# A change to a kernel

A Trainium2 kernel in raw Bass. Each change is traced through the code before it is run; then its result is given, and at the end why.

## The reference

~~~python
import numpy as np
import jax
import jax.numpy as jnp
def _softmax(x, axis=-1):
    return jax.nn.softmax(x, axis=axis)
def _gelu(x):
    return jax.nn.gelu(x, approximate=True)
def _silu(x):
    return jax.nn.silu(x)
def _sigmoid(x):
    return jax.nn.sigmoid(x)
def _layernorm(x, axis=-1, eps=1e-05):
    m = jnp.mean(x, axis=axis, keepdims=True)
    v = jnp.var(x, axis=axis, keepdims=True)
    return (x - m) / jnp.sqrt(v + eps)
def _scatter_add(tgt, idx, src, axis=0):
    return tgt.at[idx].add(src)
def _segment_sum(src, seg, n):
    return jax.ops.segment_sum(src, seg, n)
kernel_name = 'mk_gnn_ffn_d1_gnn_r8_256db6'
def setup_inputs(seed: int=0):
    np.random.seed(seed)
    _w = jnp.asarray
    def _rec_inputs():
        import jax
        import jax.numpy as jnp
        _gk = jax.random.key(seed)
        x = -8.776e-05 + 1 * jax.random.normal(jax.random.fold_in(_gk, 1), (2500, 256), jnp.float32)
        src = jax.random.randint(jax.random.fold_in(_gk, 2), (80000,), 0, 2500, jnp.int32)
        dst = jax.random.randint(jax.random.fold_in(_gk, 3), (80000,), 0, 2500, jnp.int32)
        _o = jnp.argsort(dst, stable=True)
        src = src[_o]
        dst = dst[_o]
        return (x, src, dst)
    x, src, dst = _rec_inputs()
    def _L0_gnn_setup():
        import jax, jax.numpy as jnp
        import numpy as np
        N = 2500
        E = 80000
        F_IN = 256
        H = 4
        F_OUT = 64
        NEG_SLOPE = 0.2
        key = jax.random.key(seed)
        k = jax.random.split(key, 6)
        x = jax.random.normal(k[0], (N, F_IN), jnp.float32)
        edge_src = jax.random.randint(k[1], (E,), 0, N, jnp.int32)
        edge_dst = jax.random.randint(k[2], (E,), 0, N, jnp.int32)
        W = jax.random.normal(k[3], (H, F_IN, F_OUT), jnp.float32) * (1.0 / np.sqrt(F_IN))
        a_src = jax.random.normal(k[4], (H, F_OUT), jnp.float32) * 0.1
        a_dst = jax.random.normal(k[5], (H, F_OUT), jnp.float32) * 0.1
        return {'x': x, 'edge_src': edge_src, 'edge_dst': edge_dst, 'W': W, 'a_src': a_src, 'a_dst': a_dst}
    _L0_gnn_all = _L0_gnn_setup()
    _L0_gnn_in = {k: v for k, v in _L0_gnn_all.items() if k in ('W', 'a_src', 'a_dst')}
    del _L0_gnn_all
    def _L0_ffn_setup():
        import jax, jax.numpy as jnp
        import numpy as np
        E = 8
        K = 2
        D = 256
        H = 512
        DOUT = 256
        EPS = 1e-05
        key = jax.random.key(seed)
        ks = jax.random.split(key, 9)
        s = 0.02
        return {'x': jax.random.normal(ks[0], (4, 1024, D), jnp.float32), 'gamma': 1.0 + 0.05 * jax.random.normal(ks[1], (D,), jnp.float32), 'beta': 0.05 * jax.random.normal(ks[2], (D,), jnp.float32), 'Wr': 0.01 * jax.random.normal(ks[3], (D, E), jnp.float32), 'br': jnp.zeros((E,), jnp.float32), 'W1': s * jax.random.normal(ks[4], (E, D, H), jnp.float32), 'b1': s * jax.random.normal(ks[5], (E, H), jnp.float32), 'W2': s * jax.random.normal(ks[6], (E, H, DOUT), jnp.float32), 'b2': s * jax.random.normal(ks[7], (E, DOUT), jnp.float32)}
    _L0_ffn_all = _L0_ffn_setup()
    _L0_ffn_in = {k: v for k, v in _L0_ffn_all.items() if k in ('gamma', 'beta', 'Wr', 'br', 'W1', 'b1', 'W2', 'b2')}
    del _L0_ffn_all
    return {'x': x, 'src': src, 'dst': dst, 'L0_gnn_W': _L0_gnn_in['W'], 'L0_gnn_a_src': _L0_gnn_in['a_src'], 'L0_gnn_a_dst': _L0_gnn_in['a_dst'], 'L0_ffn_gamma': _L0_ffn_in['gamma'], 'L0_ffn_beta': _L0_ffn_in['beta'], 'L0_ffn_Wr': _L0_ffn_in['Wr'], 'L0_ffn_br': _L0_ffn_in['br'], 'L0_ffn_W1': _L0_ffn_in['W1'], 'L0_ffn_b1': _L0_ffn_in['b1'], 'L0_ffn_W2': _L0_ffn_in['W2'], 'L0_ffn_b2': _L0_ffn_in['b2']}
def reference(x, src, dst, L0_gnn_W, L0_gnn_a_src, L0_gnn_a_dst, L0_ffn_gamma, L0_ffn_beta, L0_ffn_Wr, L0_ffn_br, L0_ffn_W1, L0_ffn_b1, L0_ffn_W2, L0_ffn_b2):
    import jax
    import jax.numpy as jnp
    def _L0_gnn_ref(x, edge_src, edge_dst, W, a_src, a_dst):
        import jax, jax.numpy as jnp
        import numpy as np
        N = 2500
        E = 80000
        F_IN = 256
        H = 4
        F_OUT = 64
        NEG_SLOPE = 0.2
        h = jnp.einsum('nf,hfo->nho', x, W)
        e_s = jnp.einsum('nho,ho->nh', h, a_src)
        e_d = jnp.einsum('nho,ho->nh', h, a_dst)
        scores = jax.nn.leaky_relu(e_s[edge_src] + e_d[edge_dst], NEG_SLOPE)
        m = jax.ops.segment_max(scores, edge_dst, num_segments=N)
        m = jnp.where(jnp.isfinite(m), m, 0.0)
        ex = jnp.exp(scores - m[edge_dst])
        denom = jax.ops.segment_sum(ex, edge_dst, num_segments=N)
        alpha = ex / jnp.maximum(denom[edge_dst], 1e-09)
        msg = alpha[:, :, None] * h[edge_src]
        agg = jax.ops.segment_sum(msg, edge_dst, num_segments=N)
        return jax.nn.relu(agg).reshape(N, H * F_OUT)
    def _L0_ffn_ref(x, gamma, beta, Wr, br, W1, b1, W2, b2):
        import jax, jax.numpy as jnp
        import numpy as np
        E = 8
        K = 2
        D = 256
        H = 512
        DOUT = 256
        EPS = 1e-05
        mu = jnp.mean(x, axis=-1, keepdims=True)
        var = jnp.mean(jnp.square(x - mu), axis=-1, keepdims=True)
        xn = (x - mu) * jax.lax.rsqrt(var + EPS) * gamma + beta
        logits = jnp.einsum('bsd,de->bse', xn, Wr) + br
        top_vals, top_idx = jax.lax.top_k(logits, K)
        w = jax.nn.softmax(top_vals, axis=-1)
        w_full = jnp.einsum('bsk,bske->bse', w, jax.nn.one_hot(top_idx, E, dtype=w.dtype))
        y = jnp.zeros(x.shape[:-1] + (DOUT,), x.dtype)
        for e in range(E):
            h = jax.nn.gelu(jnp.einsum('bsd,dh->bsh', xn, W1[e]) + b1[e], approximate=False)
            y_e = jnp.einsum('bsh,hd->bsd', h, W2[e]) + b2[e]
            y = y + y_e * w_full[..., e, None]
        return y
    x = x + _L0_gnn_ref(_layernorm(x, axis=-1), src, dst, L0_gnn_W, L0_gnn_a_src, L0_gnn_a_dst)
    x = x + _L0_ffn_ref(_layernorm(x, axis=-1)[None], L0_ffn_gamma, L0_ffn_beta, L0_ffn_Wr, L0_ffn_br, L0_ffn_W1, L0_ffn_b1, L0_ffn_W2, L0_ffn_b2)[0]
    return x
_drawn_inputs = setup_inputs
def setup_inputs(seed=0):
    import zlib
    import numpy as np
    out = dict(_drawn_inputs(seed))
    spreads = {'L0_ffn_br': (0.0, 0.1)}
    factors = {'L0_ffn_gamma': 5.929, 'L0_ffn_beta': 4.756, 'L0_ffn_b1': 8.0, 'L0_ffn_b2': 4.279}
    for name, (base, spread) in spreads.items():
        noise = np.random.default_rng([zlib.crc32(name.encode()), seed]).standard_normal(out[name].shape)
        drawn = base * np.exp(spread * noise) if base else spread * noise
        out[name] = jnp.asarray(drawn.astype(out[name].dtype))
    for name, factor in factors.items():
        out[name] = (out[name] * factor).astype(out[name].dtype)
    return out
~~~

## The kernel

This version passes the check below. Parts that the changes do not touch are left out, as marked.

~~~python
import concourse.bass as bass
from concourse import mybir
from contextlib import ExitStack
class Chain:
    def __init__(self, eng, sem):
        self.eng, self.sem, self.done, self.trip, self.per_trip, self.base = eng, sem, 0, 0, 0, 0
    def link(self, ins):
        self.done += 1
        ins.then_inc(self.sem, 1)
        self.eng.wait_ge(self.sem, self.done + self.trip * self.per_trip)
    def enter(self, trip, per_trip):
        self.trip, self.per_trip, self.base = trip, per_trip, self.done
    def leave(self, trips):
        assert self.done - self.base == self.per_trip, (self.done - self.base, self.per_trip)
        self.done = self.base + trips * self.per_trip
        self.trip, self.per_trip = 0, 0
def gat_moe_kernel(nc, x, src, dst, gnn_w, a_src, a_dst, gamma, beta, wr, br, w1, b1, w2, b2, out):
    fp32, bf16, i32 = mybir.dt.float32, mybir.dt.bfloat16, mybir.dt.int32
    ALU = mybir.AluOpType
    ACT = mybir.ActivationFunctionType
    AX = mybir.AxisListType
    P = 128
    N, F = x.shape
    H, _, FO = gnn_w.shape
    HF = H * FO
    KF = F // P
    E = src.shape[0]
    TPR = 5
    RL = TPR * P
    Q = E // RL
    assert Q * RL == E and Q <= P
    NB = (N + P - 1) // P
    LASTB = N - (NB - 1) * P
    CHUNKS = E // P
    G = (CHUNKS + 2 * NB - 1) // 2
    NT = 2 * G
    PH = 32
    NPH = (NT + PH - 1) // PH
    TG = (NPH * PH + P - 1) // P
    TABT = TG * P
    RING = 128
    AHEAD = 80
    SUB = P // PH
    KINDS = 3
    BT = 8
    GB = BT // 2
    NBAT = NT // BT
    PB = PH // BT
    assert NT % BT == 0 and CHUNKS * P == E and RING % PH == 0 and H * PH == P
    MW = HF + H
    NE, _, HID = w1.shape
    FC = HID // P
    BS = P
    TOP = 2
    NBLK = (TOP * N + NE * (BS - 1)) // BS
    EG = (N + BS - 1) // BS
    BIG = 1e38
    EPS = 1e-5
    h_tab = nc.dram_tensor("h_tab", (NB * P, MW), fp32).ap()
    ed_tab = nc.dram_tensor("ed_tab", (TABT * P + NB * P, H), fp32).ap()
    ed_parts = ed_tab[0:TABT * P, :].rearrange("(t i r) h -> i t (r h)", i=SUB, r=PH)
    ds_tab = nc.dram_tensor("ds_tab", (CHUNKS, 2 * P), i32).ap()
    rs_tab = nc.dram_tensor("rs_tab", (TABT, P), fp32).ap()
    chain_tab = nc.dram_tensor("chain_tab", (2, 1 + TABT * SUB), fp32).ap()
    z_tab = nc.dram_tensor("z_tab", (NB * P, F), fp32).ap()
    ys_tab = nc.dram_tensor("ys_tab", (TOP * NB * P + NBLK * BS, F), fp32).ap()
    NH = NBLK
    dst_rows = dst.rearrange("(q j) -> q j", q=Q)
    dst_chunks = dst.rearrange("(c p) -> c p", p=P)
    src_chunks = src.rearrange("(c p) -> c p", p=P)
    ctx = ExitStack()
    with ctx:
        def sb(name, shape, dt=fp32):
            return ctx.enter_context(nc.sbuf_tensor(name, shape, dt))
        def sem(name):
            return ctx.enter_context(nc.semaphore(name))
        psum = ctx.enter_context(nc.psum_tensor("psum", [P, 8, 512], fp32))
        bank = [psum[:, i, :] for i in range(8)]
        ring = sb("ring", [P, RING, MW])
        ring_flat = ring[:, :, :].rearrange("p s w -> p (s w)")
        used = [0]
        def early(width, dt=fp32):
            a = ring_flat[:, used[0]:used[0] + width]
            used[0] += width
            return a if dt == fp32 else a.bitcast(dt)
        xs0 = early(NB * F).rearrange("p (b f) -> p b f", b=NB)
        xT0 = early(4 * F).rearrange("p (u b k n) -> p u b k n", u=2, b=2, k=KF)
        h_stage = early(4 * MW).rearrange("p (u b f) -> p u b f", u=2, b=2)
        wide = HF + 2 * H
        w_ext = early(KF * wide).rearrange("p (k w) -> p k w", k=KF)
        a_bc = early(2 * HF).rearrange("p (s f) -> p s f", s=2)
        w_tmp = early(2 * HF).rearrange("p (s f) -> p s f", s=2)
        q_tmp = early(NB * Q).rearrange("p (b q) -> p b q", b=NB)
        diag = early(Q)
        ends_i = early(1, i32)
        ends_f = early(1)
        drow = early(NB * RL, i32).rearrange("p (u j) -> p u j", u=NB)
# ... lines 98 to 114 left out
        qbi = early(1, i32)
        diagS = early(NB + 1)
        S_r, lo_c, hi_c, nt, T2, off = (early(NB + 1) for _ in range(6))
        S_i, lo_i, hi_i, nt_i = (early(NB + 1, i32) for _ in range(4))
        d_off, full = early(NB), early(NB)
        tile_id, blk_of, chunk, pad, d_sub, key = (early(TG) for _ in range(6))
        chunk_i = early(TG, i32)
        cmp_t = early(TG * NB).rearrange("p (g b) -> p g b", g=TG)
        cmp_o = early(TG * NB).rearrange("p (g b) -> p g b", g=TG)
        assert used[0] <= RING * MW, used
        srcP = sb("srcP", [P, NPH * PH], i32)
        Dcol = sb("Dcol", [P, NPH * PH])
        RS_all = sb("RS_all", [P, NPH, P + 1])
        exA_flat = RS_all[:, :, :].rearrange("p f e -> p (f e)")
        X, seeds = sb("X", [P, 2, P]), sb("seeds", [P, 2, P])
        runs = sb("runs", [P, KINDS, P])
        TB = sb("TB", [P, 2, P])
        edY, Fw, Z, Ex = (sb(n, [P, P]) for n in ("edY", "Fw", "Z", "Ex"))
        part_ends, ends_T, C, carries = (sb(n, [P, PH]) for n in ("part_ends", "ends_T", "C", "carries"))
        fac = sb("fac", [P, H])
        OHB = 4
        shared = sb("shared", [P, OHB * BT * P])
        dst_oh = shared[:, 0:OHB * BT * P].rearrange("p (u t d) -> p u t d", u=OHB, t=BT)
        rows = shared[0:1, 0:2 * TABT].rearrange("p (n t) -> p n t", n=2)
        acc = sb("acc", [P, NB, MW])
        acc_flat = acc[:, :, :].rearrange("p b w -> p (b w)")
        ident = sb("ident", [P, P])
        ones = sb("ones", [P, P])
        iota_f = sb("iota_f", [P, P])
        pcol = sb("pcol", [P, 1])
        spos = sb("spos", [P, NB], i32)
        e_node = sb("e_node", [P, NB, 2 * H])
        KH = KINDS * H
        at_links = [0]
        def link_row(width, rows_=PH):
            a = links[0:rows_, at_links[0]:at_links[0] + width]
            at_links[0] += width
            return a
        links = sb("links", [P, 2400])
        rs_part = link_row(NPH * PH, P).rearrange("p (f r) -> p f r", f=NPH)
        goes = [link_row(2 * P + 1) for _ in range(2)]
# ... lines 156 to 161 left out
        old, fm, fm1 = sb("old", [1, H]), sb("fm", [1, H]), sb("fm1", [1, H])
        oh_row = sb("oh_row", [1, P])
        edB_flat = sb("tail_consts", [P, 192])[:, :]
        wr_sb = edB_flat[:, 0:KF * NE].rearrange("p (k e) -> p k e", k=KF)
        at = KF * NE
        br_bc = edB_flat[:, at:at + NE]
        NCOL = NE * FC + 2 * KF
        col_rows = edB_flat[0:NCOL, at + NE:at + NE + P]
        col_T = edB_flat[:, at + NE + P:at + NE + P + NCOL]
        b1_T = col_T[:, 0:NE * FC]
        wr_g, wr_b = (edB_flat[:, at + NE + n * KF * NE:at + NE + (n + 1) * KF * NE]
                      .rearrange("p (k e) -> p k e", k=KF) for n in range(2))
        wr_sum, wr_off = (edB_flat[:, at + NE + 2 * KF * NE + n * NE:at + NE + 2 * KF * NE + (n + 1) * NE]
                          for n in range(2))
        assert (2 * KF + 2) * NE <= P
        gamma_col, beta_col = col_T[:, NE * FC:NE * FC + KF], col_T[:, NE * FC + KF:NCOL]
        at += NE + P + NCOL
        assert at <= 192
        b2_bc = links[:, 0:NE * F].rearrange("p (e f) -> p e f", e=NE)
        used[0] = 0
        late = early
        xn1 = late(NB * F).rearrange("p (b f) -> p b f", b=NB)
        st1 = late(NB * 6).rearrange("p (b s) -> p b s", s=6)
        mean1, rstd1, shift1, tmp1, tmp2, top1, top2, w_a, w_b, valid = (late(NB) for _ in range(10))
        rden = late(NB * H).rearrange("p (b h) -> p b h", h=H)
        xT1 = late(4 * F).rearrange("p (u k b n) -> p u k b n", u=2, b=2, k=KF)
        upper = late(P)
        lg, eq, oh_a, oh_b, mask, pos_e, rank, tot = (
            late(NB * NE).rearrange("p (b e) -> p b e", e=NE) for _ in range(8))
        incl = late(NE * NB).rearrange("p (e b) -> p e b", e=NE)
        carry_on = late(NE * NB).rearrange("p (e b) -> p e b", e=NE)
        e_less = late(NE)
        n_blk, n_incl, n_excl = late(NE), late(NE), late(NE)
        assert (NPH - 1) * PH % RING == 0 and used[0] <= PH * MW
        used[0] = PH * MW
        x_again_flat = late(NB * F)
        x_again = x_again_flat.rearrange("p (b f) -> p b f", b=NB)
        w1_all = late(NE * KF * HID).rearrange("p (e w) -> p e w", e=NE)
        FREED = (RING - PH) * MW
        assert used[0] <= FREED
        W2_FIRST = (FREED - used[0]) // (FC * F)
        w2_all = late(NE * FC * F).rearrange("p (e c f) -> p e c f", e=NE, c=FC)
        raw_off = late(NB * NE).rearrange("p (b e) -> p b e", e=NE)
        gran = late(EG)
        n_cmp = late(NE * EG).rearrange("p (e g) -> p e g", e=NE)
        blk_cmp = late(NBLK * (NE - 1)).rearrange("p (j e) -> p j e", j=NBLK)
        blk_f = late(NBLK)
        blk_e = late(NBLK, i32)[0:1, :]
        PAIRS = TOP * NB
        pos_i, lane_i, col_i = (late(PAIRS, i32) for _ in range(3))
        lane_f = late(PAIRS // 2, bf16)
        col_f, lane32 = late(PAIRS), late(PAIRS)
        pair_f = late(PAIRS)
        iota_b = late(P // 2, bf16)
        CH = 10
        assert PAIRS % CH == 0
        col_eq = late(2 * CH * NH // 2, bf16).rearrange("p (u i c) -> p u i c", u=2, i=CH)
        who_b, who_t, node_f, spare = late(NH), late(NH), late(NH), late(NH)
        node_ix, dest_ix = late(NH, i32), late(NH, i32)
        parts = [0]
        def over_x(width):
            a = x_again_flat[:, parts[0]:parts[0] + width]
            parts[0] += width
            assert parts[0] <= NB * F
            return a
        XB = 8
        YB = 4
        xs_in = over_x(XB * F).rearrange("p (u f) -> p u f", u=XB)
        xsT = over_x(2 * KF * BS).rearrange("p (u k n) -> p u k n", u=2, k=KF)
        h_rows = over_x(2 * HID).rearrange("p (u h) -> p u h", u=2)
        hT = exA_flat[:, 0:2 * FC * BS]\
            .rearrange("p (u c n) -> p u c n", u=2, c=FC)
        y_out = shared[:, 0:YB * F].rearrange("p (u f) -> p u f", u=YB)
        OUT_SET = 4
        yA = xn1
        yB = w1_all.rearrange("p e w -> p (e w)")[:, 0:NB * F].rearrange("p (b f) -> p b f", b=NB)
        lane_oh = shared[:, 0:PAIRS * P // 2].bitcast(bf16).rearrange("p (i n) -> p i n", i=PAIRS)
        col_oh = exA_flat[:, 0:PAIRS * NH].bitcast(bf16).rearrange("p (i s c) -> p i s c", i=PAIRS, s=2)
        assert used[0] <= RING * MW, used
        s_const, s_pool, s_dve = sem("s_const"), sem("s_pool"), sem("s_dve")
        x_in, w_in, a_in, ends_in = (sem(n) for n in ("x_in", "w_in", "a_in", "ends_in"))
        pads_set, bigs_set, ed_filled = sem("pads_set"), sem("bigs_set"), sem("ed_filled")
        row_diag, row_ends, q_ready = sem("row_diag"), sem("row_ends"), sem("q_ready")
        qb_ready, half_ready, counted, ds_put = (sem(n) for n in ("qb_ready", "half_ready", "counted", "ds_put"))
        brow_in, S_diag, S_done = sem("brow_in"), sem("S_diag"), sem("S_done")
        chunks_ready, lay_in = sem("chunks_ready"), sem("lay_in")
        lay_ready, lay_T, lay_copied = sem("lay_ready"), sem("lay_T"), sem("lay_copied")
        cols_T, row_made, rows_in = sem("cols_T"), sem("row_made"), sem("rows_in")
# ... lines 250 to 252 left out
        X_SETS = ((0, NB),)
        wext_ready = sem("wext_ready")
        xn_ready, xT_done, xT_copied, h_done, h_copied = (
            sem(n) for n in ("xn_ready", "xT_done", "xT_copied", "h_done", "h_copied"))
        h_stored = [sem(f"h_stored{u}") for u in range(2)]
        e_copied = sem("e_copied")
        start_ready, next_done, spos_ready = sem("start_ready"), sem("next_done"), sem("spos_ready")
# ... lines 260 to 265 left out
        gates_made, turned_w, fac_used, fac_in = (sem(n) for n in ("gates_made", "turned_w", "fac_used", "fac_in"))
        gathered = [sem(f"gathered{u}") for u in range(RING // PH)]
        gap_made, fac_made, oh_row_ready, b2_in = (
            sem(n) for n in ("gap_made", "fac_made", "oh_row_ready", "b2_in"))
# ... lines 270 to 275 left out
        NSUM = len(sums)
# ... lines 277 to 279 left out
        SETS = ((0, 4), (4, 12), (12, NB))
# ... lines 281 to 300 left out
        def numbers(engine, table, first, count, lo, hi):
            return nc.values_load_multi_w_load_instructions(
                table[0:1, first:first + count], engines=[engine], min_val=lo, max_val=hi,
                skip_runtime_bounds_check_because="counts of a path that is bounded by its construction")[1]
        NCONST = 9
        LAYOUT_AT = (6, 7, 8)
        @block.sync
        def _(sp):
            with nc.allow_non_contiguous_dma(reason="one element a row"):
                sp.dma_start(ends_i[0:Q, :], dst_rows[:, RL - 1:RL]).then_inc(ends_in, 16)
            ds_rows = ds_tab.rearrange("c (n p) -> c n p", n=2)
            for n, chunks in enumerate((dst_chunks, src_chunks)):
                sp.dma_start(ds_rows[:, n, :], chunks).then_inc(ds_put, 16)
            sp.wait_ge(pads_set, 1)
            full = (NB - 1) * P
            sp.dma_start(xs0[:, 0:NB - 1, :], x[0:full, :].rearrange("(b p) f -> p b f", p=P))\
              .then_inc(x_in, 16)
            sp.dma_start(xs0[0:LASTB, NB - 1, :], x[full:N, :]).then_inc(x_in, 16)
            for k in range(KF):
                sp.dma_start(w_ext[:, k, 0:HF].rearrange("p (h o) -> p h o", h=H),
                             gnn_w[:, k * P:(k + 1) * P, :].rearrange("h f o -> f h o"))\
                  .then_inc(w_in, 16)
            for s, a in enumerate((a_src, a_dst)):
                sp.dma_start(a_bc[:, s, :], a.rearrange("h o -> (h o)").partition_broadcast(P))\
                  .then_inc(a_in, 16)
            sp.wait_ge(bigs_set, 1)
            fill = ed_tab[0:NPH * PH * P, :].rearrange("(p a) h -> p (a h)", p=P)
            for n in range(H):
                sp.dma_start(fill[:, n * NPH * PH:(n + 1) * NPH * PH], bigs).then_inc(ed_filled, 16)
            for i in range(NB // 2):
                sp.wait_ge(h_copied, i + 1)
                sp.dma_start(h_tab[2 * i * P:(2 * i + 2) * P, :].rearrange("(b p) f -> p b f", p=P),
                             h_stage[:, i % 2, :, :]).then_inc(h_stored[i % 2], 16)
                if i == LAYOUT_AT[0] + 1:
                    sp.wait_ge(lay_ready, 1)
                    sp.dma_start(rs_tab.rearrange("(g p) e -> p g e", p=P), RS_rows).then_inc(rs_stored, 16)
                    sp.wait_ge(row_made, 1)
                    sp.dma_start(rows.rearrange("a n t -> a (n t)"), row_src[0:2 * TG, :]).then_inc(rows_in, 16)
                    sp.wait_ge(flags_made, 1)
                    sp.dma_start(chain_tab[1:2, 0:1], bigs[0:1, 0:1]).then_inc(chain_put, 16)
                    for n in range(2):
                        sp.dma_start(chain_tab[n, n:n + TABT * SUB].rearrange("(g p i) -> p g i", p=P, i=SUB),
# ... lines 343 to 347 left out
            def load_chain(f):
                if f >= 2:
                    sp.wait_ge(gates_made, f - 1)
                first = f * PH * SUB
                sp.dma_start(goes[f % 2][:, 0:P], chain_tab[0, first:first + P].partition_broadcast(PH))\
                  .then_inc(chain_in[f % 2], 16)
                sp.dma_start(goes[f % 2][:, P:2 * P + 1], chain_tab[1, first:first + P + 1].partition_broadcast(PH))\
                  .then_inc(chain_in[f % 2], 16)
            def load_X(f):
                if f >= 2:
                    sp.wait_ge(seeds_laid, f - 1)
                for i in range(SUB):
                    sp.dma_start(X[i * PH:(i + 1) * PH, f % 2, :], ed_parts[i, f * PH:(f + 1) * PH, :])\
                      .then_inc(X_in[f % 2], 16)
# ... lines 362 to 377 left out
            def rows_of(table, first, lo, hi):
                return table[first + lo * P:first + hi * P, :].rearrange("(b p) f -> p b f", p=P)
            def load_w2(e):
                sp.dma_start(w2_all[:, e, :, :], w2[e, :, :].rearrange("(c p) f -> p c f", p=P))\
                  .then_inc(w2_in, 16)
# ... lines 383 to 417 left out
        def _(pool):
# ... lines 419 to 431 left out
            pool.indirect_dma_start(
                out=brow, out_offset=None, in_=dst_rows,
                in_offset=bass.IndirectOffsetOnAxis(ap=qbi[:, 0:1], axis=0)).then_inc(brow_in, 16)
            pool.wait_ge(q_ready, 1)
            for b in range(NB):
                pool.indirect_dma_start(
                    out=drow[:, b, :], out_offset=None, in_=dst_rows,
                    in_offset=bass.IndirectOffsetOnAxis(ap=qi[:, b:b + 1], axis=0)).then_inc(rows_got[b], 16)
            pool.wait_ge(chunks_ready, 1)
            pool.wait_ge(ds_put, 32)
            for g in range(TG):
                pool.indirect_dma_start(
                    out=lay[:, g, :], out_offset=None, in_=ds_tab,
                    in_offset=bass.IndirectOffsetOnAxis(ap=chunk_i[:, g:g + 1], axis=0)).then_inc(lay_in, 16)
            pool.wait_ge(spos_ready, 1)
            pool.wait_ge(ed_filled, 16 * H)
            for b in range(NB):
                if b % 2 == 0:
                    pool.wait_ge(e_copied, b // 2 + 1)
                pool.indirect_dma_start(
                    out=ed_tab, out_offset=bass.IndirectOffsetOnAxis(ap=spos[:, b:b + 1], axis=0),
                    in_=e_node[:, b, H:2 * H], in_offset=None).then_inc(ed_put, 16)
            pool.wait_ge(h_stored[0], 16 * ((NB // 2 + 1) // 2))
            pool.wait_ge(h_stored[1], 16 * (NB // 2 // 2))
            pool.wait_ge(lay_copied, 4)
            pool.wait_ge(early_over, 1)
            pool.wait_ge(rs_stored, 16)
            pool.wait_ge(rows_in, 16)
            pool.wait_ge(chain_put, 48)
            for t in range(NT):
                if t % BT == 0 and t >= AHEAD:
                    pool.wait_ge(batch_done, (t - AHEAD) // BT + 1)
                pool.indirect_dma_start(
                    out=ring[:, t % RING, :], out_offset=None, in_=h_tab,
                    in_offset=bass.IndirectOffsetOnAxis(ap=srcP[:, t:t + 1], axis=0))\
                    .then_inc(gathered[t // PH % len(gathered)], 16)
            def fetch_slots(j):
                u = j % XB
                if j >= XB:
                    pool.wait_ge(xsT_done, j - XB + 1)
                pool.indirect_dma_start(
                    out=xs_in[:, u, :], out_offset=None, in_=z_tab,
                    in_offset=bass.IndirectOffsetOnAxis(ap=node_ix[:, j:j + 1], axis=0)).then_inc(xs_got[u], 16)
            def put_slots(j):
                pool.wait_ge(y_ready, j + 1)
                pool.indirect_dma_start(
                    out=ys_tab, out_offset=bass.IndirectOffsetOnAxis(ap=dest_ix[:, j:j + 1], axis=0),
                    in_=y_out[:, j % YB, :], in_offset=None).then_inc(y_put[j % YB], 16)
            pool.wait_ge(where_ready, 1)
# ... lines 481 to 483 left out
            for j in range(NBLK):
                if j and j + XB - 1 < NBLK:
                    fetch_slots(j + XB - 1)
                put_slots(j)
        @block.tensor
        def _(pe):
# ... lines 490 to 496 left out
            def transposes(i):
                pe.wait_ge(xn_ready, 2 * i + 2)
                if i >= 2:
                    pe.wait_ge(xT_copied, i - 1)
                for b in range(2):
                    for k in range(KF):
                        last = pe.transpose(bank[i % 2][:, (b * KF + k) * P:(b * KF + k + 1) * P],
                                            xs0[:, 2 * i + b, k * P:(k + 1) * P], ident[:, :])
                last.then_inc(xT_done, 1)
            def project(i):
                pe.wait_ge(xT_copied, i + 1)
                if i >= 2:
                    pe.wait_ge(h_copied, i - 1)
                for b in range(2):
                    for k in range(KF):
                        last = pe.matmul(bank[2 + 2 * (i % 2) + b][:, 0:wide], xT0[:, i % 2, b, k, :],
                                         w_ext[:, k, :], start=(k == 0), stop=(k == KF - 1))
                last.then_inc(h_done, 1)
# ... lines 515 to 542 left out
            def factor(f):
                pe.wait_ge(oh_row_ready, f)
                if f > 1:
                    pe.wait_ge(fac_used, f - 1)
                return pe.matmul(soft[:, 0:H], oh_row[:, :], fm1[:, :], start=True, stop=True)
            def batch(n):
                pe.wait_ge(weighed, n + 1)
                pe.wait_ge(oh_made, n + 1)
                for g in range(GB):
                    G_at = n * GB + g
                    if G_at >= NSUM:
                        pe.wait_ge(flushed, G_at - NSUM + 1)
                    for r in range(2):
                        t = n * BT + 2 * g + r
                        pe.matmul(sums[G_at % NSUM][:, 0:MW], dst_oh[:, n % OHB, 2 * g + r, :],
                                  ring[:, t % RING, :], start=(r == 0), stop=(r == 1))
                pe.drain().then_inc(batch_done, 1)
            pe.wait_ge(consts_in, 16 * 5)
            pe.transpose(bank[7][:, 0:NCOL], col_rows, ident[0:NCOL, 0:NCOL])\
              .then_inc(b1_T_done, 1)
            pe.wait_ge(wrg_ready, 1)
            for n, w in enumerate((wr_g, wr_b)):
                for k in range(KF):
                    last = pe.matmul(bank[7][:, n * NE:(n + 1) * NE], ones[:, :], w[:, k, :],
                                     start=(k == 0), stop=(k == KF - 1))
# ... lines 568 to 589 left out
            def router(i):
                pe.wait_ge(xT1_copied, i + 1)
                for b in range(2):
                    at = (2 * i + b) * NE
                    for k in range(KF):
                        last = pe.matmul(bank[2][:, at:at + NE], xT1[:, i % 2, k, b, :], wr_g[:, k, :],
                                         start=(k == 0), stop=(k == KF - 1))
                last.then_inc(logits_done, 1)
# ... lines 598 to 677 left out
        def _(act):
            def count(b):
                act.wait_ge(rows_got[b], 16)
                act.activation(drow[:, b, :], drow[:, b, :], ACT.Sign, scale=-1.0, bias=node_half[:, b:b + 1],
                               accum_out=start[:, b:b + 1]).then_inc(counted, 1)
            def x_root(n):
                lo, hi = X_SETS[n]
                act.wait_ge(var_ready, n + 1)
                act.activation(rstd[:, lo:hi], sm1[:, lo:hi], ACT.Sqrt).then_inc(std_ready, 1)
            def turned(i):
                act.wait_ge(xT_done, i + 1)
                if i >= 2:
                    act.wait_ge(h_done, i - 1)
                act.activation(xT0[:, i % 2, :, :, :].rearrange("p b k n -> p (b k n)"), bank[i % 2],
                               ACT.Copy).then_inc(xT_copied, 1)
            act.wait_ge(half_ready, 1)
            for b in range(12):
# ... lines 695 to 704 left out
            def layout_copies(n):
                act.wait_ge(lay_T, n + 1)
                width = NPH * PH
                if n == 0:
                    act.activation(Dcol[:, 0:4 * P], soft, ACT.Copy).then_inc(lay_copied, 1)
                elif n == 1:
                    act.activation(Dcol[:, 4 * P:width], soft[:, 0:width - 4 * P], ACT.Copy)\
                       .then_inc(lay_copied, 1)
                    act.activation(srcP[:, 0:2 * P], soft[:, 2 * P:4 * P], ACT.Copy).then_inc(lay_copied, 1)
                else:
                    act.activation(srcP[:, 2 * P:width], soft[:, 0:width - 2 * P], ACT.Copy)\
                       .then_inc(lay_copied, 1)
            for i in range(NB // 2):
                if 1 < i + 1 < NB // 2:
                    turned(i + 1)
                act.wait_ge(h_done, i + 1)
                two = psum[:, 2 + 2 * (i % 2):4 + 2 * (i % 2), :]
                act.activation(e_node[:, 2 * i:2 * i + 2, :], two[:, :, HF:wide], ACT.Copy)\
                   .then_inc(e_copied, 1)
                if i >= 2:
                    act.wait_ge(h_stored[i % 2], 16 * (i // 2))
                act.activation(h_stage[:, i % 2, :, :], two[:, :, 0:MW], ACT.Copy).then_inc(h_copied, 1)
                if i in LAYOUT_AT:
                    layout_copies(LAYOUT_AT.index(i))
                if i == LAYOUT_AT[0]:
                    act.wait_ge(cols_T, 1)
                    act.activation(row_src[0:2 * TG, :], bank[7][0:2 * TG, 256:256 + P], ACT.Copy)\
                       .then_inc(row_made, 1)
            def one_hots(n):
                if n >= OHB:
                    act.wait_ge(batch_done, n - OHB + 1)
# ... lines 736 to 743 left out
            def lay_seeds(f):
                act.wait_ge(X_in[f % 2], 16 * SUB * (f // 2 + 1))
                if f >= 2:
                    act.wait_ge(z_ready, f - 1)
                act.activation(seeds[:, f % 2, :].rearrange("p (h r) -> p h r", h=H),
                               X[:, f % 2, :].rearrange("p (r h) -> p h r", h=H), ACT.Copy).then_inc(seeds_laid, 1)
            def exponents(f):
                act.wait_ge(z_ready, f + 1)
                if f:
                    act.wait_ge(turned_w, f)
                act.activation(Ex[:, :], Z[:, :], ACT.Exp).then_inc(ex_ready, 1)
                if f:
                    act.wait_ge(gap_made, f)
                    act.activation(fm[:, :], old[:, :], ACT.Exp).then_inc(fac_made, 1)
            act.wait_ge(rs_in, 16 * SUB)
            act.activation(RS_all[:, :, 0:P].rearrange("p f (h r) -> p f h r", h=H),
                           rs_part.unsqueeze(2).broadcast_to([P, NPH, H, PH]), ACT.Copy).then_inc(rs_laid, 1)
            act.wait_ge(lay_copied, 4)
            act.wait_ge(rows_read, 1)
# ... lines 763 to 781 left out
            def root(n):
                lo, hi = SETS[n]
                act.wait_ge(var_ready, n + 1 + len(X_SETS))
                act.activation(rstd1[:, lo:hi], tmp1[:, lo:hi], ACT.Sqrt).then_inc(std_ready, 1)
            def normalise(n):
                act.wait_ge(norm_ready, n + 1)
                for b in range(*SETS[n]):
                    act.activation(xn1[:, b, :], acc[:, b, 0:HF], ACT.Identity, scale=rstd1[:, b:b + 1],
                                   bias=shift1[:, b:b + 1]).then_inc(normed, 1)
            def nodes_T(lo, hi):
                for i in range(lo, hi):
                    act.wait_ge(xT1_done, i + 1)
                    if i >= 2:
                        act.wait_ge(logits_done, i - 1)
                    act.activation(xT1[:, i % 2, :, :, :].rearrange("p k b n -> p (k b n)"), bank[i % 2],
                                   ACT.Copy).then_inc(xT1_copied, 1)
            nodes_T(0, 5)
            root(0)
# ... lines 800 to 838 left out
                act.dma_start(yB[:, lo:whole, :],
                              ys_tab[first + lo * P:first + whole * P, :].rearrange("(b p) f -> p b f", p=P))\
                   .then_inc(yB_in[n], 16)
            first = (NB + NB - 1) * P
            act.dma_start(yB[0:LASTB, NB - 1, :], ys_tab[first:first + LASTB, :]).then_inc(yB_in[-1], 16)
        @block.vector
        def _(v):
            c = Chain(v, s_dve)
            v.memset(xs0[:, NB - 1, :], 0.0).then_inc(pads_set, 1)
            v.memset(bigs, -BIG).then_inc(bigs_set, 1)
            for t in (part_ends, C):
                v.memset(t[:, :], 0.0)
            v.memset(A_row[:, 0:1], -BIG)
            v.memset(D_row[:, P:P + 1], -BIG)
            v.memset(RS_all[:, :, P:P + 1], -BIG)
            v.wait_ge(ends_in, 16)
            c.link(v.tensor_copy(ends_f[0:Q, :], ends_i[0:Q, :]))
            v.wait_ge(s_const, NCONST)
            v.tensor_scalar(diag[0:Q, :], ident[0:Q, 0:Q], ends_f[0:Q, 0:1], None, ALU.mult)\
# ... lines 858 to 917 left out
            def x_normal(lo, hi):
                for b in range(lo, hi):
                    v.tensor_scalar(xs0[:, b, :], xs0[:, b, :], mean[:, b:b + 1], rstd[:, b:b + 1],
                                    ALU.subtract, ALU.mult).then_inc(xn_ready, 1)
# ... lines 922 to 982 left out
            def flush(n):
                blks = numbers(mybir.EngineType.DVE, blk_i, n * GB, GB, 0, NB - 1)
                v.wait_ge(batch_done, n + 1)
                for g in range(GB):
                    a = acc[:, bass.ds(blks[g], 1), :].rearrange("p b w -> p (b w)")
                    v.tensor_tensor(a, a, sums[(n * GB + g) % NSUM][:, 0:MW], ALU.add).then_inc(flushed, 1)
                    v.wait_ge(flushed, n * GB + g + 1)
            def gates(f):
                w, before, behind = goes[f % 2][:, 0:P], goes[f % 2][:, P:2 * P], goes[f % 2][:, P + 1:2 * P + 1]
                v.wait_ge(chain_in[f % 2], 32 * (f // 2 + 1))
                v.tensor_tensor(gF, w, before, ALU.add)
                v.tensor_tensor(gB, w, behind, ALU.add)
                v.tensor_scalar(cF, before, mF[:, 0:1], None, ALU.mult)
                v.tensor_scalar(cB, behind, mB[:, 0:1], None, ALU.mult).then_inc(gates_made, 1)
                v.wait_ge(seeds_laid, f + 1)
                c.link(v.tensor_tensor_scan(runs[:, 2, :], RS_all[:, f, 0:P], seeds[:, f % 2, :], -BIG,
                                            ALU.add, ALU.max))
                v.wait_ge(gates_made, f + 1)
            def weights(f):
                rs, rs_back, at = RS_all[:, f, 0:P], RS_all[:, f, 1:P + 1][:, ::-1], f * PH % RING
                tiles = min(PH, NT - f * PH)
                v.wait_ge(gathered[f % len(gathered)], 16 * (PH * (f // len(gathered)) + tiles))
                es, top = TB[:, 0, :], TB[:, 1, :]
                c.link(v.transpose(es.rearrange("p (h t) -> p h t", h=H),
                                   ring[:, at:at + PH, HF:MW].rearrange("p t h -> p h t")))
                v.tensor_tensor_scan(runs[:, 0, :], rs, es, -BIG, ALU.add, ALU.max)
                c.link(v.tensor_tensor_scan(runs[:, 1, :], rs_back, es[:, ::-1], -BIG, ALU.add, ALU.max))
                c.link(v.tensor_copy(part_ends[:, 0:KH], runs[:, :, :].rearrange("p n e -> p (n e)")[:, PH - 1::PH]))
                c.link(v.transpose(ends_T[:, :], part_ends[:, :]))
                for i in range(SUB):
                    last = v.tensor_copy(E_row[0:KH, i::SUB], ends_T[i * PH:i * PH + KH, :])
                c.link(last)
                v.tensor_tensor_scan(A_row[0:KH, 1:P + 1], gF[0:KH], E_row[0:KH], A_row[0:KH, 0:1], ALU.add, ALU.max)
                c.link(v.tensor_tensor_scan(D_row[0:KH, 0:P][:, ::-1], gB[0:KH][:, ::-1], E_row[0:KH][:, ::-1],
                                            -BIG, ALU.add, ALU.max))
                v.scalar_tensor_tensor(t1[0:KH], A_row[0:KH, 0:P], mF[0:KH, 0:1], cF[0:KH], ALU.mult, ALU.add)
                c.link(v.scalar_tensor_tensor(t2[0:KH], D_row[0:KH, 1:P + 1], mB[0:KH, 0:1], cB[0:KH],
                                              ALU.mult, ALU.add))
                for i in range(SUB):
                    last = v.tensor_tensor(C[i * PH:i * PH + KH, :], t1[0:KH, i::SUB], t2[0:KH, i::SUB], ALU.add)
                c.link(last)
                c.link(v.transpose(carries[:, :], C[:, :]))
                starts = runs[:, 0::2, 0::PH]
                c.link(v.tensor_tensor(starts, starts, carries[:, 0:4 * H].rearrange("p (n h) -> p n h", n=2)[:, :, 0:H],
                                       ALU.max))
                v.tensor_tensor_scan(Fw[:, :], rs, runs[:, 0, :], -BIG, ALU.add, ALU.max)
                c.link(v.tensor_tensor_scan(edY[:, :], rs, runs[:, 2, :], -BIG, ALU.add, ALU.max))
                c.link(v.tensor_tensor(Fw[:, PH - 1::PH], Fw[:, PH - 1::PH], carries[:, H:2 * H][:, ::-1], ALU.max))
                c.link(v.tensor_tensor_scan(top[:, ::-1], rs_back, Fw[:, ::-1], -BIG, ALU.add, ALU.max))
                if f:
                    v.tensor_tensor(old[:, :], carries[0:1, 0:H], edY[0:1, 0::PH], ALU.add)
                c.link(v.tensor_tensor(TB[:, :, :], TB[:, :, :], edY[:, :].unsqueeze(1).broadcast_to([P, 2, P]), ALU.add))
                c.link(v.scalar_tensor_tensor(TB[:, :, :], TB[:, :, :], 0.2, TB[:, :, :], ALU.mult, ALU.max))
                v.tensor_tensor(Z[:, :], es, top, ALU.subtract).then_inc(z_ready, 1)
                if f:
                    c.link(v.scalar_tensor_tensor(old[:, :], old[:, :], 0.2, old[:, :], ALU.mult, ALU.max))
                    v.tensor_tensor(old[:, :], old[:, :], top[0:1, 0::PH], ALU.subtract).then_inc(gap_made, 1)
                    v.tensor_scalar(oh_row[:, :], iota_f[0:1, :], d_first[:, f:f + 1], None, ALU.is_equal)
                c.link(v.tensor_copy(A_row[0:KH, 0:1], A_row[0:KH, P:P + 1]))
            def factor(f):
                if f:
                    v.wait_ge(fac_made, f)
                    v.tensor_scalar(fm1[:, :], fm[:, :], -1.0, None, ALU.add).then_inc(oh_row_ready, 1)
            def turn(f):
                v.wait_ge(ex_ready, f + 1)
                v.transpose(exP[:, f % 2, :], Ex[:, :]).then_inc(turned_w, 1)
            def rescale(f):
                blk = numbers(mybir.EngineType.DVE, blk_i, f * PH // 2, 1, 0, NB - 1)[0]
                v.tensor_scalar(fac[:, :], soft[:, 0:H], 1.0, None, ALU.add).then_inc(fac_used, 1)
                v.wait_ge(fac_used, f)
                num = acc[:, bass.ds(blk, 1), 0:HF].rearrange("p b (h o) -> p (b h) o", h=H)
                den = acc[:, bass.ds(blk, 1), HF:MW].rearrange("p b h -> p (b h)")
                v.tensor_tensor(num, num, fac[:, :].unsqueeze(2).broadcast_to([P, H, FO]), ALU.mult)
                c.link(v.tensor_tensor(den, den, fac[:, :], ALU.mult))
            def weigh(n):
                f, t0 = n // PB, n * BT
                at, of = t0 % RING, t0 % PH
                if n % PB == 0:
                    v.wait_ge(turned_w, f + 1)
                ex = exP[:, f % 2, :].rearrange("p (h t) -> p t h", h=H)[:, of:of + BT, :]
                msg = ring[:, at:at + BT, 0:HF].rearrange("p t (h o) -> p t h o", h=H)
                v.tensor_tensor(msg, msg, ex.unsqueeze(3).broadcast_to([P, BT, H, FO]), ALU.mult)
                v.tensor_copy(ring[:, at:at + BT, HF:MW], ex).then_inc(weighed, 1)
            v.wait_ge(rs_laid, 1)
            v.wait_ge(acc_zeroed, 1)
            v.wait_ge(lay_copied, 4)
# ... lines 1069 to 1120 left out
            def sum_x(n):
                lo, hi = SETS[n]
                of = slice(lo, hi)
                c.link(v.tensor_tensor(x1_h[:, of, :, :], x1_h[:, of, :, :],
                                       rden[:, of, :].unsqueeze(3).broadcast_to([P, hi - lo, H, FO]), ALU.mult))
                v.wait_ge(x_again_in[n], 48 if hi == NB else 16)
                v.scalar_tensor_tensor(x1[:, of, :], x1[:, of, :], 0.0, x_again[:, of, :], ALU.max, ALU.add)\
                 .then_inc(x1_made, 1)
# ... lines 1129 to 1144 left out
            def scales(n):
                of = slice(*SETS[n])
                v.wait_ge(std_ready, n + 1 + len(X_SETS))
                c.link(v.reciprocal(rstd1[:, of], rstd1[:, of]))
                v.scalar_tensor_tensor(shift1[:, of], mean1[:, of], -1.0, rstd1[:, of],
                                       ALU.mult, ALU.mult).then_inc(norm_ready, 1)
# ... lines 1151 to 1169 left out
            def each_b(t):
                return t.unsqueeze(1).broadcast_to([P, NB, NE])
            def each_e(t):
                return t.unsqueeze(2).broadcast_to([P, NB, NE])
# ... lines 1174 to 1255 left out
            def turned_copy(j):
                u = j % 2
                v.wait_ge(xsT_done, j + 1)
                if j >= 2:
                    v.wait_ge(l1_done, j - 1)
                for k in range(KF):
                    v.tensor_scalar(xsT[:, u, k, :], bank[u][:, k * P:(k + 1) * P], gamma_col[:, k:k + 1],
                                    beta_col[:, k:k + 1], ALU.mult, ALU.add).then_inc(xsT_copied, 1)
            def rows_copy(j):
                u = j % 2
                v.wait_ge(l1_done, j + 1)
                if j >= 2:
                    v.wait_ge(hT_done, j - 1)
                v.tensor_copy(h_rows[:, u, :], bank[2 + u][:, 0:HID]).then_inc(rows_copied, 1)
            def add_b2(j):
                e = v.value_load(blk_e[0:1, j:j + 1], min_val=0, max_val=NE - 1)
                v.wait_ge(l2_done, j + 1)
                if j >= YB:
                    v.wait_ge(y_put[j % YB], 16 * (j // YB))
                v.tensor_tensor(y_out[:, j % YB, :], bank[6 + j % 2][:, 0:F],
                                b2_bc[:, bass.ds(e, 1), :].rearrange("p e f -> p (e f)"), ALU.add)\
                 .then_inc(y_ready, 1)
# ... lines 1278 to 1299 left out
_INS = ["x", "src", "dst", "L0_gnn_W", "L0_gnn_a_src", "L0_gnn_a_dst", "L0_ffn_gamma", "L0_ffn_beta",
        "L0_ffn_Wr", "L0_ffn_br", "L0_ffn_W1", "L0_ffn_b1", "L0_ffn_W2", "L0_ffn_b2"]
def kernel(**inputs):
# ... lines 1303 to 1308 left out
    for name in _INS:
        a = _np.ascontiguousarray(inputs[name])
        arrays[f"in_{name}"] = a
        args.append(nc.dram_tensor(f"in_{name}", a.shape, _mybir.dt.from_np(a.dtype), kind="ExternalInput").ap())
    x = inputs["x"]
    args.append(nc.dram_tensor("out", x.shape, _mybir.dt.from_np(_np.dtype("float32")), kind="ExternalOutput").ap())
# ... lines 1315 to 1318 left out
~~~

## The check

Each version is built for the chip and then run in the instruction-level simulator with its race detector on. The run must end, and the outputs must be finite and agree with the reference within bounds. A version can fail by a data race, a semaphore race, a deadlock, NaN or inf, wrong values, a read of memory that it has not written, or a refusal by the build. The simulator fills memory that was never written with NaN and refuses most reads of bytes that still belong to an earlier tile.

## Change 1, to the kernel above

~~~diff
--- before.py
+++ after.py
@@ -38,7 +38,7 @@
     NPH = (NT + PH - 1) // PH
     TG = (NPH * PH + P - 1) // P
     TABT = TG * P
-    RING = 128
+    RING = 96
     AHEAD = 80
     SUB = P // PH
     KINDS = 3
@@ -48,6 +48,8 @@
     PB = PH // BT
     assert NT % BT == 0 and CHUNKS * P == E and RING % PH == 0 and H * PH == P
     MW = HF + H
+    ROW = HF + 16
+    SPACE = RING * ROW + 8192
     NE, _, HID = w1.shape
     FC = HID // P
     BS = P
@@ -56,7 +58,7 @@
     EG = (N + BS - 1) // BS
     BIG = 1e38
     EPS = 1e-5
-    h_tab = nc.dram_tensor("h_tab", (NB * P, MW), fp32).ap()
+    h_tab = nc.dram_tensor("h_tab", (NB * P, ROW), fp32).ap()
     ed_tab = nc.dram_tensor("ed_tab", (TABT * P + NB * P, H), fp32).ap()
     ed_parts = ed_tab[0:TABT * P, :].rearrange("(t i r) h -> i t (r h)", i=SUB, r=PH)
     ds_tab = nc.dram_tensor("ds_tab", (CHUNKS, 2 * P), i32).ap()
@@ -68,6 +70,8 @@
     dst_rows = dst.rearrange("(q j) -> q j", q=Q)
     dst_chunks = dst.rearrange("(c p) -> c p", p=P)
     src_chunks = src.rearrange("(c p) -> c p", p=P)
+    def slot(t):
+        return (t + PH) % RING
     ctx = ExitStack()
     with ctx:
         def sb(name, shape, dt=fp32):
@@ -76,8 +80,9 @@
             return ctx.enter_context(nc.semaphore(name))
         psum = ctx.enter_context(nc.psum_tensor("psum", [P, 8, 512], fp32))
         bank = [psum[:, i, :] for i in range(8)]
-        ring = sb("ring", [P, RING, MW])
-        ring_flat = ring[:, :, :].rearrange("p s w -> p (s w)")
+        space = sb("space", [P, SPACE])
+        ring_flat = space[:, :]
+        ring = ring_flat[:, 0:RING * ROW].rearrange("p (s w) -> p s w", s=RING)
         used = [0]
         def early(width, dt=fp32):
             a = ring_flat[:, used[0]:used[0] + width]
@@ -85,7 +90,7 @@
             return a if dt == fp32 else a.bitcast(dt)
         xs0 = early(NB * F).rearrange("p (b f) -> p b f", b=NB)
         xT0 = early(4 * F).rearrange("p (u b k n) -> p u b k n", u=2, b=2, k=KF)
-        h_stage = early(4 * MW).rearrange("p (u b f) -> p u b f", u=2, b=2)
+        h_stage = early(4 * ROW).rearrange("p (u b f) -> p u b f", u=2, b=2)
         wide = HF + 2 * H
         w_ext = early(KF * wide).rearrange("p (k w) -> p k w", k=KF)
         a_bc = early(2 * HF).rearrange("p (s f) -> p s f", s=2)
@@ -121,7 +126,7 @@
         chunk_i = early(TG, i32)
         cmp_t = early(TG * NB).rearrange("p (g b) -> p g b", g=TG)
         cmp_o = early(TG * NB).rearrange("p (g b) -> p g b", g=TG)
-        assert used[0] <= RING * MW, used
+        assert used[0] <= SPACE, used
         srcP = sb("srcP", [P, NPH * PH], i32)
         Dcol = sb("Dcol", [P, NPH * PH])
         RS_all = sb("RS_all", [P, NPH, P + 1])
@@ -192,15 +197,15 @@
         carry_on = late(NE * NB).rearrange("p (e b) -> p e b", e=NE)
         e_less = late(NE)
         n_blk, n_incl, n_excl = late(NE), late(NE), late(NE)
-        assert (NPH - 1) * PH % RING == 0 and used[0] <= PH * MW
-        used[0] = PH * MW
+        assert slot((NPH - 1) * PH) == 0 and slot((NPH - 2) * PH) == 2 * PH and used[0] <= PH * ROW
+        used[0] = PH * ROW
         x_again_flat = late(NB * F)
         x_again = x_again_flat.rearrange("p (b f) -> p b f", b=NB)
-        w1_all = late(NE * KF * HID).rearrange("p (e w) -> p e w", e=NE)
-        FREED = (RING - PH) * MW
+        FREED = 2 * PH * ROW
         assert used[0] <= FREED
         W2_FIRST = (FREED - used[0]) // (FC * F)
         w2_all = late(NE * FC * F).rearrange("p (e c f) -> p e c f", e=NE, c=FC)
+        assert FREED <= used[0]
         raw_off = late(NB * NE).rearrange("p (b e) -> p b e", e=NE)
         gran = late(EG)
         n_cmp = late(NE * EG).rearrange("p (e g) -> p e g", e=NE)
@@ -218,6 +223,9 @@
         col_eq = late(2 * CH * NH // 2, bf16).rearrange("p (u i c) -> p u i c", u=2, i=CH)
         who_b, who_t, node_f, spare = late(NH), late(NH), late(NH), late(NH)
         node_ix, dest_ix = late(NH, i32), late(NH, i32)
+        assert used[0] <= RING * ROW, used
+        used[0] = RING * ROW
+        w1_all = late(NE * KF * HID).rearrange("p (e w) -> p e w", e=NE)
         parts = [0]
         def over_x(width):
             a = x_again_flat[:, parts[0]:parts[0] + width]
@@ -237,7 +245,7 @@
         yB = w1_all.rearrange("p e w -> p (e w)")[:, 0:NB * F].rearrange("p (b f) -> p b f", b=NB)
         lane_oh = shared[:, 0:PAIRS * P // 2].bitcast(bf16).rearrange("p (i n) -> p i n", i=PAIRS)
         col_oh = exA_flat[:, 0:PAIRS * NH].bitcast(bf16).rearrange("p (i s c) -> p i s c", i=PAIRS, s=2)
-        assert used[0] <= RING * MW, used
+        assert used[0] <= SPACE, used
         s_const, s_pool, s_dve = sem("s_const"), sem("s_pool"), sem("s_dve")
         x_in, w_in, a_in, ends_in = (sem(n) for n in ("x_in", "w_in", "a_in", "ends_in"))
         pads_set, bigs_set, ed_filled = sem("pads_set"), sem("bigs_set"), sem("ed_filled")
@@ -311,7 +319,7 @@
             ds_rows = ds_tab.rearrange("c (n p) -> c n p", n=2)
             for n, chunks in enumerate((dst_chunks, src_chunks)):
                 sp.dma_start(ds_rows[:, n, :], chunks).then_inc(ds_put, 16)
-            sp.wait_ge(pads_set, 1)
+            sp.wait_ge(pads_set, 2)
             full = (NB - 1) * P
             sp.dma_start(xs0[:, 0:NB - 1, :], x[0:full, :].rearrange("(b p) f -> p b f", p=P))\
               .then_inc(x_in, 16)
@@ -462,7 +470,7 @@
                 if t % BT == 0 and t >= AHEAD:
                     pool.wait_ge(batch_done, (t - AHEAD) // BT + 1)
                 pool.indirect_dma_start(
-                    out=ring[:, t % RING, :], out_offset=None, in_=h_tab,
+                    out=ring[:, slot(t), :], out_offset=None, in_=h_tab,
                     in_offset=bass.IndirectOffsetOnAxis(ap=srcP[:, t:t + 1], axis=0))\
                     .then_inc(gathered[t // PH % len(gathered)], 16)
             def fetch_slots(j):
@@ -555,7 +563,7 @@
                     for r in range(2):
                         t = n * BT + 2 * g + r
                         pe.matmul(sums[G_at % NSUM][:, 0:MW], dst_oh[:, n % OHB, 2 * g + r, :],
-                                  ring[:, t % RING, :], start=(r == 0), stop=(r == 1))
+                                  ring[:, slot(t), 0:MW], start=(r == 0), stop=(r == 1))
                 pe.drain().then_inc(batch_done, 1)
             pe.wait_ge(consts_in, 16 * 5)
             pe.transpose(bank[7][:, 0:NCOL], col_rows, ident[0:NCOL, 0:NCOL])\
@@ -723,7 +731,7 @@
                    .then_inc(e_copied, 1)
                 if i >= 2:
                     act.wait_ge(h_stored[i % 2], 16 * (i // 2))
-                act.activation(h_stage[:, i % 2, :, :], two[:, :, 0:MW], ACT.Copy).then_inc(h_copied, 1)
+                act.activation(h_stage[:, i % 2, :, 0:MW], two[:, :, 0:MW], ACT.Copy).then_inc(h_copied, 1)
                 if i in LAYOUT_AT:
                     layout_copies(LAYOUT_AT.index(i))
                 if i == LAYOUT_AT[0]:
@@ -845,6 +853,7 @@
         def _(v):
             c = Chain(v, s_dve)
             v.memset(xs0[:, NB - 1, :], 0.0).then_inc(pads_set, 1)
+            v.memset(h_stage[:, :, :, MW:ROW], 0.0).then_inc(pads_set, 1)
             v.memset(bigs, -BIG).then_inc(bigs_set, 1)
             for t in (part_ends, C):
                 v.memset(t[:, :], 0.0)
@@ -999,7 +1008,7 @@
                                             ALU.add, ALU.max))
                 v.wait_ge(gates_made, f + 1)
             def weights(f):
-                rs, rs_back, at = RS_all[:, f, 0:P], RS_all[:, f, 1:P + 1][:, ::-1], f * PH % RING
+                rs, rs_back, at = RS_all[:, f, 0:P], RS_all[:, f, 1:P + 1][:, ::-1], slot(f * PH)
                 tiles = min(PH, NT - f * PH)
                 v.wait_ge(gathered[f % len(gathered)], 16 * (PH * (f // len(gathered)) + tiles))
                 es, top = TB[:, 0, :], TB[:, 1, :]
@@ -1056,7 +1065,7 @@
                 c.link(v.tensor_tensor(den, den, fac[:, :], ALU.mult))
             def weigh(n):
                 f, t0 = n // PB, n * BT
-                at, of = t0 % RING, t0 % PH
+                at, of = slot(t0), t0 % PH
                 if n % PB == 0:
                     v.wait_ge(turned_w, f + 1)
                 ex = exP[:, f % 2, :].rearrange("p (h t) -> p t h", h=H)[:, of:of + BT, :]
~~~

### Trace

1. The diff, hunk by hunk.
- `RING` 128 to 96. It sizes the ring and the `gathered` list.
- `ROW = HF + 16` = 272 and `SPACE = 96 * 272 + 8192` = 34304 words are new.
- `h_tab` rows go from 260 to 272 words.
- `slot(t) = (t + 32) % 96` is new.
- `ring` becomes a view of the first 26112 words of `space`.
- `h_stage` grows by 48 words, and the early assert uses `SPACE`.
- The late layout changes: `FREED`, the place of `w1_all`, the asserts.
- sync waits `pads_set` for 2, and vector adds a memset of the pad columns of `h_stage`.
- The gather, matmul, `weights` and `weigh` use `slot`; the matmul reads `0:MW`.
- The ACT copy writes `0:MW` of `h_stage`.

2. Constants. N=2500, NB=20, CHUNKS=625, G=664//2=332, NT=664, NPH=695//32=21, TG=6, TABT=768, NBAT=83, PB=4, MW=260. `RING % PH` = 0. The first slots of phases 0, 1, 2, 3 are 32, 64, 0, 32. Phase 18 starts at 608%96=32, phase 19 at 640%96=64, phase 20 at 672%96=0. Both slot asserts hold. Since starts are multiples of 32, `at:at + PH` never wraps; batches start on multiples of 8, so `at:at + BT` never wraps either.

3. Can a gather overwrite a tile still in use? Tile t replaces tile t-96. At t=96 the pool waits `(96 - 80)//8 + 1` = 3 batches, so tiles 0..23 are finished and tiles 96..103 replace 0..7. At t=320 the wait is 31 batches, tiles 0..247, and tile 224 is replaced. At t=656 it is 73 batches, tiles 0..583; tile 560 is replaced. `pe.drain().then_inc(batch_done, 1)` marks the reads finished; the Trainium skill's PSUM page says a drain waits for the engine to go fully idle. `weigh` and `weights` for those tiles come earlier through `weighed`. The margin is 16 tiles.

4. Can the smaller ring starve a wait? `AHEAD` and the `batch_done` formula are unchanged, so every gather is permitted at exactly the same batch as before. No new cycle arises.

5. Do three `gathered` semaphores mix phases? Phase 3 shares number 0 with phase 0. Its first gather, t=96, needs three batches done; batch 0 needs `weighed`, which follows `weights(0)` and its wait for 512. In general phase f+3 needs 4f+3 batches, which lie inside phase f, so phase f's wait has passed. For f=20 the target is 16*(32*6 + 24) = 3456; phases 2, 5, 8, 11, 14 and 17 give 32 tiles each and phase 20 gives 24. The counts match.

6. The last phase reads 32 tiles with only 24 gathered. Slots 24..31 hold tiles 568..575 of phase 17, whose `HF:MW` columns `weigh` had written with finite values. No unwritten bytes come in here.

7. The twelve extra columns: who writes them? `v.memset(h_stage[:, :, :, MW:ROW], 0.0)` does, in an SBUF fp32 pattern VectorE may write. sync waits `pads_set` for 2 before its later `h_tab` stores, and both increments are needed for that value. ACT writes only `0:MW`, which is disjoint. Ten stores cover all 20 blocks of `h_tab`, 272 wide on both sides. The gather is 272 on both sides. Matmul, `es` and `msg` stop at MW, so pad values reach no result.

8. Early data under the ring. Previously words above 80*260 = 20800 were first overwritten after batch 0; now slots up to 95 (26112 words) can be overwritten from t=63 back, with no batch wait. `drow` ends at 24211 by addition (5120+1024+1088+528+512+512+2500+125+2+12800). Its readers feed the counts behind `spos`, and the pool has waited `spos_ready`. `lay`, `RS_rows`, `row_src` and the chain sources are covered by `lay_copied`, `rs_stored`, `rows_in`, `chain_put`, and `early_over` stands before the loop. The placements after `drow` and the increment of `early_over` are left out, but these waits precede the first gather. No printed reader escapes them.

9. Late layout. The first part adds up to 8304 words, within 8704, still under the last phase. `x_again` takes 8704..13824, slots 32..50, held by phase 18. `W2_FIRST` = (17408 - 13824)//1024 = 3, and formerly (24960 - 21632)//1024 = 3, so that number does not move. `w2_all` ends at 22016, satisfying `assert FREED <= used[0]`. The small tables add 1839 words to 23855, below 26112, in slots of phase 19, the same phase they lay under before. `w1_all` takes exactly 8192 words, ending at 34304 = `SPACE`.

10. Do the late loads wait long enough? Formerly `w1_all` ended at 21632, slot 83, phase 18, and the first three `w2` experts also lay in phase 18 slots, so their gate must cover phase 18. `x_again` formerly lay in slots 32..51, phase 17, and now lies under phase 18. Its loading lines are left out. The single `FREED` bound points to one common gate, but this cannot be settled by a printed line. `w1_all` now lies outside the ring over early data only, which is dead by then.

11. Space. `space` is 137216 bytes, 4096 more than the old ring. The printed allocations add: `srcP`+`Dcol` 5376, `RS_all` 10836, `X`/`seeds`/`runs`/`TB` 4608, the four P-wide tensors 2048, the four PH-wide 512, `fac` 16, `shared` 16384, `acc` 20800, `ident`/`ones`/`iota_f` 1536, `pcol`+`spos`+`e_node` 724, `links` 9600, `old`/`fm`/`fm1`/`oh_row` 560, `tail_consts` 768. The total is 210984. The Trainium skill's SBUF page gives about 208 KiB usable, 212992. About 2 KB remains; `exP` and `blk_i` are defined in left-out lines and may be separate or overlaid on `links`. The printed sum fits; the full total cannot be formed.

12. Weighing. No certain fault appears. The open risks are the tight space (a build refusal) first, then the gate of `x_again` (a race). The riskiest printed access is the gather into `ring[:, slot(t), :]`, closed by `pool.wait_ge(batch_done, (t - AHEAD) // BT + 1)`. The forecast is that the version should pass.

Verdict before the run: it passes the check (chance of passing: 71 in 100).

### Result

The version passed the check. It also gave the right result on a Trainium2 chip.

## Why change 1 passed

A near version produced NaN or inf:

~~~text
NonfiniteError: h_tab has 1536 nan elements, 4.411764705882353% of the runs that the gather moves
~~~

From that version to this one:

~~~diff
--- before.py
+++ after.py
@@ -320,5 +320,5 @@
             for n, chunks in enumerate((dst_chunks, src_chunks)):
                 sp.dma_start(ds_rows[:, n, :], chunks).then_inc(ds_put, 16)
-            sp.wait_ge(pads_set, 1)
+            sp.wait_ge(pads_set, 2)
             full = (NB - 1) * P
             sp.dma_start(xs0[:, 0:NB - 1, :], x[0:full, :].rearrange("(b p) f -> p b f", p=P))\
@@ -338,6 +338,6 @@
             for i in range(NB // 2):
                 sp.wait_ge(h_copied, i + 1)
-                sp.dma_start(h_tab[2 * i * P:(2 * i + 2) * P, 0:MW].rearrange("(b p) f -> p b f", p=P),
-                             h_stage[:, i % 2, :, 0:MW]).then_inc(h_stored[i % 2], 16)
+                sp.dma_start(h_tab[2 * i * P:(2 * i + 2) * P, :].rearrange("(b p) f -> p b f", p=P),
+                             h_stage[:, i % 2, :, :]).then_inc(h_stored[i % 2], 16)
                 if i == LAYOUT_AT[0] + 1:
                     sp.wait_ge(lay_ready, 1)
@@ -854,4 +854,5 @@
             c = Chain(v, s_dve)
             v.memset(xs0[:, NB - 1, :], 0.0).then_inc(pads_set, 1)
+            v.memset(h_stage[:, :, :, MW:ROW], 0.0).then_inc(pads_set, 1)
             v.memset(bigs, -BIG).then_inc(bigs_set, 1)
             for t in (part_ends, C):
~~~

The easiest place to break was the padding. `ROW = HF + 16` makes each `h_tab` row 272 words, while ACT fills only `h_stage[:, i % 2, :, 0:MW]`, that is 260. The indirect gather moves whole rows into `ring[:, slot(t), :]`, so the last 12 words also need a writer.

In this version `v.memset(h_stage[:, :, :, MW:ROW], 0.0)` supplies it, `sp.wait_ge(pads_set, 2)` puts both memsets before every store to `h_tab`, and the full-width store carries the zeros to `h_tab`.

The near version stored only `0:MW` and had no such memset. Its message fits exactly: 128 gathered rows times 12 words is 1536, and 12/272 is 4.41 %. One gather's rows are therefore the likely object of the message.

The rule comes from the check and the message: memory never written is NaN, and a gather that moves it fails, although `ring[:, slot(t), 0:MW]` keeps the padding out of the sums. Harm from that padding on a chip was not run.

The shorter ring holds because tile t replaces tile t-96, while `pool.wait_ge(batch_done, (t - AHEAD) // BT + 1)` has already retired tiles 16 beyond the replaced batch.

The trace in hindsight. Step 7 decided it: it names the writer of the twelve words, the wait and the full-width stores, which is exactly where the near version failed. Recounts agree: 664 tiles, 3456 for the last `gathered` wait, `drow` ending at 24211, tables ending at 23855, `space` 4096 bytes larger, and a printed sum of 210984.

Step 8 rested on left-out lines for `early_over` and the `spos` chain, step 10 for the gate of `x_again`, and step 11 for `exP` and `blk_i`. The pass settles the space doubt for the build, and shows no race on `x_again` in the simulator; the gate itself stays unprinted.

To carry over. When a table's row is padded and an indirect gather moves whole rows, check that every padding word is written at the source, ordered before the store, and stored at full width, even if no later operand reads it.
